# A change to a kernel

A Trainium2 kernel in raw Bass. Each change is traced through the code before it is run; then its result is given, and at the end why.

## The inputs

From the reference program:

~~~python
kernel_name = 'mk_seq_postln_d1_jaxref_r4_e1f632'
~~~

The reference program's inputs, by name, type and shape:

~~~text
L0_attn_X: float32 [8, 1024, 256]
L0_attn_W_Q: float32 [256, 256]
L0_attn_W_K: float32 [256, 256]
L0_attn_W_V: float32 [256, 256]
L0_ffn_w_gate: float32 [704, 256]
L0_ffn_w_up: float32 [704, 256]
L0_ffn_w_down: float32 [256, 704]
~~~

## The kernel

This version passes the check below. Parts that the changes do not touch are left out, as marked.

~~~python
from contextlib import ExitStack
import concourse.bass as bass
from concourse import mybir
F32 = mybir.dt.float32
F32R = mybir.dt.float32r
I32 = mybir.dt.int32
ALU = mybir.AluOpType
ACT = mybir.ActivationFunctionType
AX_X = mybir.AxisListType.X
NB = 8
L = 1024
D = 256
F = 704
P = 128
QB = 16
NT = L // P
TILES = NB * NT
DH = D // P
CW = 512
FC = 6
# ... lines 21 to 23 left out
GAMMA = 0.9
# ... lines 25 to 32 left out
X_STEP = {1: 0, 5: 1}
# ... lines 34 to 37 left out
class Batch:
    def __init__(self, b, reg=None):
        self.b, self.reg = b, reg
    def lin(self, k, c):
        return k * self.b + c if self.reg is None else self.reg * k + (k + c)
    def odd(self, plus=0):
        return (self.b + plus) % 2 if self.reg is None else (self.reg + (1 + plus)) % 2
    def has_next(self):
        return self.reg is not None or 0 <= self.b < NB - 1
class Tile:
    def __init__(self, batch, j, lag):
        self.batch, self.off, self.lag = batch, j - lag, lag
        self.slot = (j - lag) % NT
    def n(self, k=1, c=0):
        return self.batch.lin(NT * k, k * self.off + c)
    def ok(self):
        return self.batch.reg is not None or 0 <= NT * self.batch.b + self.off < TILES
# ... lines 55 to 62 stand in the diff
        def sb(name, shape, dt=F32):
            return ctx.enter_context(nc.sbuf_tensor(name, shape, dt))
        def ps(name, shape):
            return ctx.enter_context(nc.psum_tensor(name, shape, F32))
        def sem(name):
            return ctx.enter_context(nc.semaphore(name))
        wqkv_h = sb("wqkv_h", [P, DH, 3 * D], F32R)
        wqkv_l = sb("wqkv_l", [P, DH, 3 * D], F32R)
# ... lines 71 to 74 left out
        k_h = sb("k_h", [P, 2 * DH * L], F32R)
        k_l = sb("k_l", [P, 2 * DH * L], F32R)
        v_h = sb("v_h", [P, 2 * NT * D], F32R)
        v_l = sb("v_l", [P, 2 * NT * D], F32R)
        q_h = sb("q_h", [P, 2, DH, CW], F32R)
        q_l = sb("q_l", [P, 2, DH, CW], F32R)
        xt_h = sb("xt_h", [P, DH, CW], F32R)
        xt_l = sb("xt_l", [P, DH, CW], F32R)
        pt_h = sb("pt_h", [P, NT, P], F32R)
        pt_l = sb("pt_l", [P, NT, P], F32R)
        xqt_h = sb("xqt_h", [P, DH, P], F32R)
        xqt_l = sb("xqt_l", [P, DH, P], F32R)
        ht_h = sb("ht_h", [P, FC, P], F32R)
        ht_l = sb("ht_l", [P, FC, P], F32R)
# ... lines 89 to 95 stand in the diff
        rot_b = sb("rot_b", [P, 2, CW])
        r1 = sb("r1", [P, D])
        x1 = sb("x1", [P, 4, D])
# ... lines 99 to 120 left out
        ps_s = ps("ps_s", [P, 2, CW])
        ps_t = ps("ps_t", [P, 2, 4, P])
        ps_g = ps("ps_g", [P, 2, CW])
# ... lines 124 to 135 stand in the diff
        pt_done = sem("pt_done")
        o_done = sem("o_done")
        xqt_done = sem("xqt_done")
# ... lines 139 to 145 stand in the diff
        wt_done = sem("wt_done")
        exp_done = sem("exp_done")
        pth_done = sem("pth_done")
        xqth_done = sem("xqth_done")
        hth_done = sem("hth_done")
        xth_done = sem("xth_done")
        tanh_done = sem("tanh_done")
        kqh_done = sem("kqh_done")
# ... lines 154 to 156 left out
        wqkvh_done = sem("wqkvh_done")
# ... lines 158 to 160 left out
        ptl_done = sem("ptl_done")
# ... lines 162 to 193 left out
        xtl_done = sem("xtl_done")
        vl_done = sem("vl_done")
        rotmul_done = sem("rotmul_done")
        wqkvl_done = sem("wqkvl_done")
# ... lines 198 to 201 left out
        rot_done = sem("rot_done")
        kql_done = sem("kql_done")
# ... lines 204 to 230 left out
        def values_chunk(batch, j):
            return V_STEP.get(j) if batch.has_next() else None
        def projecting(batch, j):
            return rotation(batch, j) is not None or values_chunk(batch, j) is not None
        WR = FC + 2
        WG = FC + 3
        x1_flat = x1[:].rearrange("p a n -> p (a n)")
# ... lines 238 to 243 stand in the diff
        def w_rows(n):
            return LAST if n == FC - 1 else P
        def w_values(n):
            return w_buffers[n][0:w_rows(n), 0:2 * D if n < FC else F]
        def w_magnitude(n):
            return w_magnitudes[n % 2][0:w_rows(n), 0:2 * D if n < FC else F]
        def w_scale(n):
            return w_scales[n % 3][0:w_rows(n), :, 0:(2 * D if n < FC else F) // QB]
        def w_bank(g):
            return (ps_o if g < 5 and g % 2 == 0 else ps_y)[:].rearrange("p (a n) -> p a n", a=4)
        def w_bank_free(g):
# ... lines 255 to 266 stand in the diff
                return dram[bass.ds(tile.n(), 1)].rearrange("o p d -> (o p) d")
            def load_weights(n):
                if n in w_load_after:
                    sp.wait_ge(wt_done, w_load_after[n])
                if n < FC:
                    for g, w in enumerate((wg, wu)):
                        sp.dma_start(w_values(n)[:, g * D:(g + 1) * D], w[n * P:n * P + w_rows(n), :])\
                            .then_inc(w_arrived[n], 16)
                else:
# ... lines 276 to 293 stand in the diff
                t = Tile(batch, j, 0)
                if t.ok():
# ... lines 296 to 304 stand in the diff
                if j == 5 and batch.has_next():
                    wait(sp, rotmul_done, batch.lin(8, 8 + 4))
                    sp.dma_start(rope_t[:], rope[1]).then_inc(rope_in, 16)
                t = Tile(batch, j, LAG)
                if t.ok():
                    wait(sp, y2_done, t.n(1, 1))
                    sp.dma_start(tile_of(out_tiles, t), yout[:]).then_inc(out_stored, 16)
            def after_step(j):
                if j == 0:
                    for n in range(FC, WR):
                        load_weights(n)
            run_batches(sp, step, after_step)
# ... lines 317 to 328 stand in the diff
                for i, src in enumerate(sources):
# ... lines 330 to 338 stand in the diff
                    product(ps_g[:, m, :],
                            [(wqkv_h[:, a, cols], wqkv_l[:, a, cols], xt_h[:, a, :], xt_l[:, a, :])
                             for a in range(DH)], done if m == 1 else None)
            def values(bank):
                for n in range(4):
                    rows = slice(n * P, (n + 1) * P)
                    product(bank[:, n // 2, (n % 2) * D:(n % 2 + 1) * D],
                            [(xt_h[:, a, rows], xt_l[:, a, rows], wqkv_h[:, a, 2 * D:], wqkv_l[:, a, 2 * D:])
                             for a in range(DH)], v_done if n == 3 else None)
            def weight_transposes(g):
                if g < FC:
                    pe.wait_ge(wquant_done, g + 1)
                    sources = [w_values(g)[:, m * P:(m + 1) * P] for m in range(4)]
                else:
                    pe.wait_ge(wquant_done, WR)
                    sources = [h[:, a, c * P:(c + 1) * P] for c in (2 * (g - FC), 2 * (g - FC) + 1) for a in range(2)]
# ... lines 355 to 382 stand in the diff
                cols = slice((j % 4) * P, (j % 4 + 1) * P)
                product(ps_s[:, kc, :],
                        [(q_h[:, j // 4, a, cols], q_l[:, j // 4, a, cols], key(k_h, a, kc), key(k_l, a, kc))
                         for a in range(DH)], s_done if kc == 1 else None)
            def gate_up(r):
                for g in range(2):
                    cols = slice(r * FH, (r + 1) * FH)
                    product(ps_g[:, g, 0:FH],
                            [(xqt_h[:, a, :], xqt_l[:, a, :], wgu_h[:, a, g, cols], wgu_l[:, a, g, cols])
                             for a in range(DH)], gu_done if g == 1 else None)
            def step(batch, j):
# ... lines 394 to 401 stand in the diff
                rot, c_v = rotation(batch, j), values_chunk(batch, j)
                if now.ok():
                    wait(pe, kql_done, batch.lin(4, 3 + j // 4))
# ... lines 405 to 408 left out
                if rot is not None or c_v is not None:
                    wait(pe, h_done, dn.n(2, 2))
                    if not dn.ok():
                        pe.wait_ge(rotmul_done, 6)
                        pe.wait_ge(vl_done, 2)
# ... lines 414 to 431 stand in the diff
                    if isinstance(gu.n(), int) and gu.n() == 0:
                        pe.wait_ge(wtl_done, WG)
# ... lines 434 to 448 stand in the diff
                    if rot is not None:
                        wait(pe, rotmul_done, batch.lin(8, 8 * rot[2] + 2 * rot[3] + 2))
                    if c_v is not None:
                        wait(pe, vl_done, batch.lin(2, 2 + c_v + 1))
                    gate_up(0)
                if fin.ok():
# ... lines 455 to 458 left out
                    product(ps_y[:, 0:D], [(ht_h[:, n, :], ht_l[:, n, :], wd_h[:, n, :], wd_l[:, n, :])
                                           for n in range(FC)], y_done)
                if dn.ok():
# ... lines 462 to 469 stand in the diff
                    wait(pe, h_done, gu.n(2, 1))
                    gate_up(1)
            def after_step(j):
                for g in {0: (3, 4), 1: range(5, WG)}.get(j, ()):
                    weight_transposes(g)
# ... lines 475 to 493 stand in the diff
                if n >= 2:
                    act.wait_ge(wgrid_done, n - 1)
                nc.scalar.activation(w_magnitude(n), w_values(n), ACT.Abs, scale=MAGIC).then_inc(wabs_done, 1)
            def weight_high(g):
                act.wait_ge(wt_done, g + 1)
                if g < FC:
                    r = w_rows(g)
                    dst = wgu_h[:, :, :, g * P:g * P + r].rearrange("p a g n -> p g a n")
                    src = w_bank(g).rearrange("p (g a) n -> p g a n", g=2)[:, :, :, 0:r]
                else:
                    m = g - FC
# ... lines 505 to 524 stand in the diff
            act.wait_ge(v_done, 1)
# ... lines 526 to 543 stand in the diff
                def tanh(tile, r):
                    wait(act, gu_done, tile.n(2, r + 1))
# ... lines 546 to 548 left out
                    nc.scalar.activation(th[:, r, :], ps_g[:, 0, 0:FH], ACT.Tanh, scale=0.5).then_inc(tanh_done, 1)
                if dn.ok():
                    tanh(dn, 1)
                if prev.ok():
                    wait(act, o_done, prev.n())
                    for g in range(2):
                        wait(act, pt_done, prev.n(2, g + 1))
                        nc.scalar.copy(pt_h[:, 4 * g:4 * g + 4, :], ps_t[:, g]).then_inc(pth_done, 1)
# ... lines 557 to 561 left out
                def high_of_turned():
                    which, c, on, n = turned
                    wait(act, rot_done, batch.lin(8, 8 * on + 2 * n + 2))
                    wait(act, s_done, batch.lin(NT, 4 if which == 0 and on else 0))
# ... lines 566 to 576 left out
                if c is not None:
                    wait(act, v_done, batch.lin(2, 2 + c + 1))
                    wait(act, o_done, batch.lin(NT, 0))
                    v_high(batch.odd(1), c)
                def x1_high():
                    if gu.ok():
                        wait(act, xqt_done, gu.n(1, 1))
                        wait(act, gu_done, gu.n(2, 0))
                        nc.scalar.copy(xqt_h[:], ps_xqt).then_inc(xqth_done, 1)
# ... lines 586 to 590 left out
                def exponential():
                    if now.ok():
# ... lines 593 to 595 left out
                        if j == 0 and batch.b == 0 and batch.reg is None:
                            act.wait_ge(wqkvl_done, 2)
                        nc.scalar.activation(prob[:], ps_s[:].rearrange("p a n -> p (a n)"), ACT.Exp,
                                             bias=nmax[:, now.slot % 2:now.slot % 2 + 1], scale=1.0,
                                             accum_out=esum[:, now.slot % 2:now.slot % 2 + 1])\
                            .then_inc(exp_done, 1)
                if j in X_STEP and batch.has_next():
# ... lines 603 to 611 stand in the diff
                if gu.ok():
                    tanh(gu, 0)
# ... lines 614 to 620 left out
                if dn.ok():
                    wait(act, y_done, dn.n())
                    wait(act, ht_done, dn.n(2, 1))
                    nc.scalar.copy(ht_h[:, 0:4, :], ps_t[:, 0]).then_inc(hth_done, 1)
                    wait(act, ht_done, dn.n(2, 2))
                    nc.scalar.copy(ht_h[:, 4:FC, :], ps_t[:, 1, 0:2]).then_inc(hth_done, 1)
            def after_step(j):
                if j == 0:
                    weight_high(3)
                    weight_high(4)
                    for n in range(5, WR):
                        weight_magnitude(n)
                elif j == 1:
                    for g in range(5, WG):
                        weight_high(g)
            run_batches(act, step, after_step)
        @block.vector
        def _(dve):
            tt = nc.vector.tensor_tensor
# ... lines 640 to 657 stand in the diff
            def block_scales(sc, done, sign=1):
                nc.vector.tensor_scalar(sc[:, 1, :], sc[:, 2, :], TIES_DOWN / 6.0, MIN_SCALE, ALU.mult, ALU.max)
                nc.vector.tensor_scalar(sc[:, 0, :], sc[:, 2, :], sign / 6.0, sign * MIN_SCALE, ALU.mult,
# ... lines 661 to 664 left out
            def probs_low(tile, g):
                wait(dve, pth_done, tile.n(2, g + 1))
                tt(pt_l[:, 4 * g:4 * g + 4, :], ps_t[:, g], pt_h[:, 4 * g:4 * g + 4, :].bitcast(F32),
                   ALU.subtract).then_inc(ptl_done, 1)
            def h_low(tile, g):
                lo, n = ((0, 4), (4, 2))[g]
                wait(dve, hth_done, tile.n(2, g + 1))
                tt(ht_l[:, lo:lo + n, :], ps_t[:, g, 0:n], ht_h[:, lo:lo + n, :].bitcast(F32),
                   ALU.subtract).then_inc(htl_done, 1)
            def magic(e, done):
                nc.vector.tensor_scalar(e, e, SUBNORMAL, MAGIC, ALU.max, ALU.mult).then_inc(done, 1)
            def weight_units(rounds):
                for n in rounds:
                    dve.wait_ge(w_arrived[n], 32 if n < FC else 16)
# ... lines 679 to 687 left out
                for n in rounds:
                    v, sc = w_values(n), w_scale(n)
                    dve.wait_ge(hinv_done, n + 1)
                    tt(blocks(v), blocks(v), sc[:, 1, :].unsqueeze(2).to_broadcast([v.shape[0], sc.shape[2], QB]),
                       ALU.mult).then_inc(wn_done, 1)
            def weight_grid(rounds):
                for n in rounds:
                    dve.wait_ge(wabs_done, n + 1)
                    stt(out=w_values(n), in0=w_magnitude(n), scalar=FLOOR, in1=w_values(n), op0=ALU.max,
                        op1=ALU.add).then_inc(wshift_done, 1)
                for n in rounds:
                    dve.wait_ge(wshift_done, n + 1)
                    stt(out=w_values(n), in0=w_magnitude(n), scalar=FLOOR, in1=w_values(n), op0=ALU.max,
                        op1=ALU.subtract).then_inc(wgrid_done, 1)
            def weight_low(g):
                dve.wait_ge(wth_done, g + 1)
                if g < FC:
                    r = w_rows(g)
                    dst = wgu_l[:, :, :, g * P:g * P + r].rearrange("p a g n -> p g a n")
                    hi = wgu_h[:, :, :, g * P:g * P + r].rearrange("p a g n -> p g a n")
                    src = w_bank(g).rearrange("p (g a) n -> p g a n", g=2)[:, :, :, 0:r]
                else:
                    m = g - FC
                    dst = wd_l[:, 2 * m:2 * m + 2, :].rearrange("p c (a n) -> p c a n", a=2)
# ... lines 712 to 755 stand in the diff
                now, prev, gu, dn, fin, end = (Tile(batch, j, lag) for lag in range(6))
                rot, c_v = rotation(batch, j), values_chunk(batch, j)
                def silu(tile, r):
                    wait(dve, tanh_done, tile.n(2, r + 1))
                    stt(out=th[:, r, :], in0=th[:, r, :], scalar=1.0, in1=ps_g[:, 0, 0:FH],
                        op0=ALU.add, op1=ALU.mult).then_inc(silu_done, 1)
# ... lines 762 to 765 left out
                    stt(out=h[:, tile.slot % 2, r * FH:(r + 1) * FH], in0=th[:, r, :], scalar=0.5,
                        in1=ps_g[:, 1, 0:FH], op0=ALU.mult, op1=ALU.mult).then_inc(h_done, 1)
# ... lines 768 to 770 left out
                def h_max():
                    if dn.ok():
                        wait(dve, h_done, dn.n(2, 2))
                        wait(dve, hq_done, dn.n())
                        block_max(hv, hsc, hmax_done)
                def h_scales():
                    if dn.ok():
                        wait(dve, hmax_done, dn.n(1, WR + 1))
                        block_scales(hsc, hscale_done)
                def h_reciprocals():
                    if dn.ok():
                        wait(dve, hscale_done, dn.n(1, WR + 1))
                        reciprocals(hsc, hinv_done)
# ... lines 784 to 788 left out
                def x_grid():
                    if gu.ok():
                        wait(dve, xshift_done, gu.n(1, 1))
                        stt(out=xv[:], in0=xe[:], scalar=FLOOR, in1=xv[:], op0=ALU.max, op1=ALU.subtract)\
                            .then_inc(xgrid_done, 1)
                def xqt_low():
# ... lines 795 to 805 stand in the diff
                        nc.vector.reciprocal(rinv[:], esum[:, prev.slot % 2:prev.slot % 2 + 1])\
                            .then_inc(rinv_done, 1)
# ... lines 808 to 817 left out
                def h_shift():
                    if dn.ok():
                        wait(dve, hmagic_done, dn.n(1, 1))
                        tt(hv, hv, he[:], ALU.add).then_inc(hshift_done, 1)
                if projecting(batch, j):
# ... lines 823 to 831 left out
                    if rot is not None:
                        which, c, on, n = rot
                        wait(dve, rope_in, batch.lin(32, 32 * on + 16 * (c + 1)))
                        wait(dve, k_done if which else q_done, batch.lin(2, 2 * on + c + 1))
                        wait(dve, kql_done, batch.lin(4, 4 * on + n))
# ... lines 837 to 840 left out
                    else:
                        wait(dve, vh_done, batch.lin(2, 2 + c_v + 1))
                        v_low(batch.odd(1), c_v)
                        xqt_low()
                        h_magic()
                    h_shift()
# ... lines 847 to 869 stand in the diff
                    wait(dve, o_done, prev.n(1, 1))
                    stt(out=r1[:], in0=ps_o[:, 0:D], scalar=rinv[:, 0:1], in1=xres[:],
                        op0=ALU.mult, op1=ALU.add).then_inc(r1_done, 1)
# ... lines 873 to 879 left out
                if prev.ok():
# ... lines 881 to 883 left out
                    nc.vector.tensor_scalar(ve1[:], mv1[:, 1:2], EPS, None, ALU.add).then_inc(ve1_done, 1)
                if gu.ok():
                    silu(gu, 0)
                if prev.ok():
                    wait(dve, rs1_done, prev.n(1, 1))
                    nc.vector.tensor_scalar(x1[:, prev.slot % 4, :], r1[:], mv1[:, 0:1], rs1[:, 0:1],
                                            ALU.subtract, ALU.mult).then_inc(x1_done, 1)
                if fin.ok():
                    wait(dve, y_done, fin.n(1, 1))
                    wait(dve, y2_done, fin.n())
                    tt(r2[:], ps_y[:, 0:D], x1[:, fin.slot % 4, :], ALU.add).then_inc(r2_done, 1)
# ... lines 895 to 915 left out
                if fin.ok():
                    wait(dve, mv2_done, fin.n(1, 1))
                    wait(dve, rs2_done, fin.n())
                    nc.vector.tensor_scalar(ve2[:], mv2[:, 1:2], EPS, None, ALU.add).then_inc(ve2_done, 1)
            def after_step(j):
# ... lines 921 to 927 left out
                elif j == 1:
                    for g in range(5, WG):
                        weight_low(g)
            run_batches(dve, step, after_step)
        @block.gpsimd
        def _(pool):
# ... lines 934 to 951 stand in the diff
                n = src.shape[1] // QB
                return tt(blocks(dst), blocks(src), sc[:, which, :].unsqueeze(2).to_broadcast([P, n, QB]), ALU.mult)
            def weight_values(n):
                pool.wait_ge(wgrid_done, n + 1)
# ... lines 956 to 978 stand in the diff
                now, prev, gu, dn, fin = (Tile(batch, j, lag) for lag in range(5))
                rot = rotation(batch, j)
                turned = rotation(batch, j - 1)
                hv = h[:, dn.slot % 2, 0:F]
                def h_units():
                    if dn.ok():
                        wait(pool, hinv_done, dn.n(1, WR + 1))
                        times_scale(hv, hv, hsc, 1).then_inc(hn_done, 1)
# ... lines 987 to 990 left out
                def low_of_turned():
                    which, c, on, n = turned
                    wait(pool, kqh_done, batch.lin(4, 4 * on + n + 1))
                    rotated_low(which, batch.odd(on), c)
                if projecting(batch, j):
                    if turned is not None:
                        rotate_odd()
                    h_units()
                    x_quantised()
                    if turned is not None:
# ... lines 1001 to 1009 stand in the diff
                if dn.ok():
                    wait(pool, hgrid_done, dn.n(1, 1))
                    times_scale(hv, hv, hsc, 0).then_inc(hq_done, 1)
                if prev.ok():
                    wait(pool, ve1_done, prev.n(1, 1))
                    wait(pool, x1_done, prev.n())
                    tt(rs1[:], ve1[:], mhalf[:], ALU.pow).then_inc(rs1_done, 1)
                if now.ok():
                    wait(pool, exp_done, now.n(1, 1))
                    lo = L - P - P * j
                    tt(prob[:], prob[:], decay_t[:, lo:lo + L], ALU.mult).then_inc(decayed, 1)
# ... lines 1021 to 1024 left out
                if fin.ok():
                    wait(pool, ve2_done, fin.n(1, 1))
                    wait(pool, y2_done, fin.n())
                    tt(rs2[:], ve2[:], mhalf[:], ALU.pow).then_inc(rs2_done, 1)
# ... lines 1029 to 1037 left out
def tables():
# ... lines 1039 to 1042 left out
    decay = np.power(f(GAMMA), np.abs(p - c + (L - P)).astype(f)).astype(f)
# ... lines 1044 to 1051 left out
    rope = np.stack([cos * scale, sin * scale, cos * down, sin * down], 0).astype(f)
    rope = rope.reshape(4, 2, CW, half).transpose(1, 3, 0, 2)
    return decay, np.ascontiguousarray(rope), np.eye(P, dtype=f)
def kernel(L0_attn_X, L0_attn_W_Q, L0_attn_W_K, L0_attn_W_V, L0_ffn_w_gate, L0_ffn_w_up, L0_ffn_w_down):
    import numpy as np
    import concourse.bacc as bacc
    from concourse.bass_utils import run_bass_kernel_spmd
    def even_then_odd(w):
        w = np.asarray(w)
        return np.ascontiguousarray(np.concatenate([w[:, 0::2], w[:, 1::2]], axis=1))
# ... lines 1062 to 1067 stand in the diff
        "w_gate": np.ascontiguousarray(L0_ffn_w_gate),
        "w_up": np.ascontiguousarray(L0_ffn_w_up),
        "w_down": np.ascontiguousarray(L0_ffn_w_down),
        "decay": decay,
        "rope": rope,
# ... lines 1073 to 1081 left out
~~~

## The check

Each version is built for the chip and then run in the instruction-level simulator with its race detector on. The run must end, and the outputs must be finite and agree with the reference within bounds. A version can fail by a data race, a semaphore race, a deadlock, NaN or inf, wrong values, a read of memory that it has not written, or a refusal by the build. The simulator fills memory that was never written with NaN and refuses most reads of bytes that still belong to an earlier tile.

## Change 1, to the kernel above

~~~diff
--- before.py
+++ after.py
@@ -55,8 +55,8 @@
 def wait(eng, sem, value):
     if not isinstance(value, int) or value > 0:
         eng.wait_ge(sem, value)
-def build(nc, x, wq, wk, wv, wg, wu, wd, decay, rope, ident_in, out):
-    x_pairs = x.rearrange("b (n a p) d -> (b n) p a d", a=2, p=P)
+def build(nc, x, xt, wq, wk, wv, wg, wu, wd, decay, rope, ident_in, out):
+    x_chunks = xt.rearrange("q (a p) n -> q p a n", p=P)
     x_tiles = x.rearrange("b (n p) d -> (b n) p d", p=P)
     out_tiles = out.rearrange("b (n p) d -> (b n) p d", p=P)
     with ExitStack() as ctx:
@@ -89,7 +89,7 @@
         ident = sb("ident_sb", [P, P])
         decay_t = sb("decay_t", [P, DTW])
         rope_t = sb("rope_t", [P, 4, CW])
-        xin = sb("xin", [P, 2, 2, D])
+        xin = sb("xin", [P, DH, CW])
         xres = sb("xres", [P, D])
         prob = sb("prob", [P, L])
         rot_a = sb("rot_a", [P, 2, CW])
@@ -124,12 +124,12 @@
         ps_o = ps("ps_o", [P, CW])
         ps_y = ps("ps_y", [P, CW])
         ps_xqt = ps_y[:, D:2 * D].rearrange("p (h n) -> p h n", h=DH)
-        xin_in = [sem("xin_in0"), sem("xin_in1")]
+        xin_in = sem("xin_in")
         xres_in = sem("xres_in")
         rope_in = sem("rope_in")
         ident_arrived = sem("ident_arrived")
         decay_arrived = sem("decay_arrived")
-        wqkv_arrived = sem("wqkv_arrived")
+        wqkv_arrived = [sem("wk_arrived"), sem("wq_arrived"), sem("wv_arrived")]
         w_arrived = [sem("w_arrived%d" % n) for n in range(FC + 2)]
         out_stored = sem("out_stored")
         s_done = sem("s_done")
@@ -139,7 +139,6 @@
         gu_done = sem("gu_done")
         ht_done = sem("ht_done")
         y_done = sem("y_done")
-        xt_done = sem("xt_done")
         k_done = sem("k_done")
         q_done = sem("q_done")
         v_done = sem("v_done")
@@ -238,6 +237,8 @@
         th_flat = th[:].rearrange("p a n -> p (a n)")
         w_buffers = [decay_t[:, 0:2 * D], decay_t[:, 2 * D:4 * D], x1_flat[:, 0:2 * D], h[:, 0, 0:F], h[:, 1, 0:F],
                      x1_flat[:, 2 * D:4 * D], h[:, 0, 0:F], h[:, 1, 0:F]]
+        rot_buffers = (rot_a[:], rot_b[:])
+        rot_borrowed = (prob[:].rearrange("p (a n) -> p a n", a=2), h[:, :, 0:CW])
         w_load_after = {FC: 4, FC + 1: 5}
         w_magnitudes = [he[:], th_flat]
         w_scales = [hsc[:]] + [t[:, 0:3 * (F // QB)].rearrange("p (a n) -> p a n", a=3) for t in (r2, yout)]
@@ -255,12 +256,12 @@
             return g if g > 5 else g - 1
         @block.sync
         def _(sp):
-            def load_pair(pair_q, at, value_sem):
-                sp.dma_start(xin[:, pair_q % 2], at).then_inc(value_sem, 16)
-            def pair_src(batch, q):
+            def load_chunk(batch, q):
                 if batch.reg is None:
-                    return x_pairs[batch.lin(4, q)]
-                return x_pairs[bass.ds(batch.lin(4, q), 1)].rearrange("o p a d -> (o p) a d")
+                    src = x_chunks[batch.lin(2, q)]
+                else:
+                    src = x_chunks[bass.ds(batch.lin(2, q), 1)].rearrange("o p a n -> (o p) a n")
+                sp.dma_start(xin[:], src).then_inc(xin_in, 16)
             def tile_of(dram, tile):
                 if tile.batch.reg is None:
                     return dram[tile.n()]
@@ -276,18 +277,19 @@
                     a = n - FC
                     sp.dma_start(w_values(n), wd[a * P:(a + 1) * P, :]).then_inc(w_arrived[n], 16)
             sp.dma_start(ident[:], ident_in).then_inc(ident_arrived, 16)
-            load_pair(0, x_pairs[0], xin_in[0])
-            load_pair(1, x_pairs[1], xin_in[1])
+            load_chunk(Batch(0), 0)
             sp.dma_start(rope_t[:], rope[0]).then_inc(rope_in, 16)
             load_weights(0)
             load_weights(1)
-            for q in range(2, 4):
-                sp.wait_ge(xt_done, q - 1)
-                load_pair(q, x_pairs[q], xin_in[q % 2])
-            for n in range(2, FC):
-                load_weights(n)
+            sp.wait_ge(xtl_done, 1)
+            load_chunk(Batch(0), 1)
+            load_weights(2)
+            load_weights(5)
             sp.wait_ge(rotmul_done, 4)
             sp.dma_start(rope_t[:], rope[1]).then_inc(rope_in, 16)
+            sp.wait_ge(rot_done, 4)
+            load_weights(3)
+            load_weights(4)
             sp.wait_ge(wt_done, 2)
             sp.dma_start(decay_t[:], decay).then_inc(decay_arrived, 16)
             def step(batch, j):
@@ -296,9 +298,8 @@
                     wait(sp, r1_done, t.n())
                     sp.dma_start(xres[:], tile_of(x_tiles, t)).then_inc(xres_in, 16)
                 if j in (0, 2) and batch.has_next():
-                    for q in (j, j + 1):
-                        wait(sp, xt_done, batch.lin(4, 4 + q - 1))
-                        load_pair(q, pair_src(batch, 4 + q), xin_in[q % 2])
+                    wait(sp, xtl_done, batch.lin(2, 2 + j // 2))
+                    load_chunk(batch, 2 + j // 2)
                 if j == 1 and batch.has_next():
                     wait(sp, rotmul_done, batch.lin(8, 8))
                     sp.dma_start(rope_t[:], rope[0]).then_inc(rope_in, 16)
@@ -317,12 +318,12 @@
             sp.wait_ge(out_stored, 16 * TILES)
         @block.tensor
         def _(pe):
-            def product(dst, terms, last_inc):
+            def product(dst, terms, last_inc, start=True, stop=True):
                 n = len(terms)
                 for i, (a_h, a_l, b_h, b_l) in enumerate(terms):
-                    pe.matmul(dst, a_h, b_h, start=(i == 0), stop=False)
+                    pe.matmul(dst, a_h, b_h, start=(start and i == 0), stop=False)
                     pe.matmul(dst, a_h, b_l, start=False, stop=False)
-                    mm = pe.matmul(dst, a_l, b_h, start=False, stop=(i == n - 1))
+                    mm = pe.matmul(dst, a_l, b_h, start=False, stop=(stop and i == n - 1))
                 if last_inc is not None:
                     mm.then_inc(last_inc, 1)
             def transposes(dst, sources, done):
@@ -330,9 +331,6 @@
                     r = src.shape[0]
                     mm = pe.transpose(dst[:, i, 0:r], src, ident[0:r, 0:r])
                 mm.then_inc(done, 1)
-            def x_transposes(q):
-                transposes(ps_t[:, q % 2], [xin[:, q % 2, a, hh * P:(hh + 1) * P] for hh in range(DH) for a in range(2)],
-                           xt_done)
             def project(which, done):
                 for m in range(2):
                     cols = slice(which * D + m * P, which * D + (m + 1) * P)
@@ -355,28 +353,21 @@
                 if w_bank_free(g) > 0:
                     pe.wait_ge(wtl_done, w_bank_free(g))
                 transposes(w_bank(g), sources, wt_done)
-            pe.wait_ge(ident_arrived, 16)
-            for q in range(2):
-                pe.wait_ge(xin_in[q], 16)
-                x_transposes(q)
             pe.wait_ge(wqkvl_done, 1)
-            pe.wait_ge(xtl_done, 2)
+            pe.wait_ge(xtl_done, 1)
             project(1, k_done)
             pe.wait_ge(wqkvl_done, 2)
             values(ps_s)
             pe.wait_ge(rotmul_done, 2)
             project(0, q_done)
-            for q in range(2, 4):
-                pe.wait_ge(xin_in[q % 2], 32)
-                x_transposes(q)
-            pe.wait_ge(xtl_done, 4)
+            pe.wait_ge(xtl_done, 2)
             pe.wait_ge(vl_done, 1)
             values(ps_s)
-            weight_transposes(0)
-            weight_transposes(1)
             pe.wait_ge(rotmul_done, 4)
             project(1, k_done)
-            weight_transposes(2)
+            pe.wait_ge(ident_arrived, 16)
+            for g in range(3):
+                weight_transposes(g)
             def scores(batch, j, kc):
                 def key(t, a, kc):
                     return t[:, bass.ds(batch.odd() * (DH * L) + (a * L + kc * CW), CW)]
@@ -394,8 +385,6 @@
                 now, prev, gu, dn, fin = (Tile(batch, j, lag) for lag in range(5))
                 if prev.ok():
                     wait(pe, decayed, prev.n(1, 1))
-                    if j - 1 in X_STEP and batch.has_next():
-                        wait(pe, xtl_done, batch.lin(4, 4 + 2 * X_STEP[j - 1] + 2))
                     for g in range(2):
                         wait(pe, htl_done, fin.n(2, g + 1))
                         transposes(ps_t[:, g], [prob[:, n * P:(n + 1) * P] for n in range(4 * g, 4 * g + 4)], pt_done)
@@ -414,18 +403,13 @@
                         wait(pe, rotmul_done, 8 if j else 6)
                 if rot is not None:
                     which, c, on, _ = rot
-                    wait(pe, xtl_done, batch.lin(4, 4 * on + 2 * c + 2))
+                    wait(pe, xtl_done, batch.lin(2, 2 * on + c + 1))
                     project(which, k_done if which else q_done)
                 if c_v is not None:
-                    wait(pe, xtl_done, batch.lin(4, 4 + 2 * c_v + 2))
+                    wait(pe, xtl_done, batch.lin(2, 2 + c_v + 1))
                     values(ps_g)
                 if now.ok():
                     scores(batch, j, 1)
-                if j in X_STEP and batch.has_next():
-                    for q in (2 * X_STEP[j], 2 * X_STEP[j] + 1):
-                        wait(pe, ptl_done, prev.n(2, q % 2 + 1))
-                        wait(pe, xin_in[q % 2], batch.lin(32, 32 + 16 * (q // 2 + 1)))
-                        x_transposes(q)
                 if gu.ok():
                     wait(pe, xq_done, gu.n(1, 1))
                     wait(pe, r2_done, fin.n())
@@ -434,15 +418,18 @@
                     transposes(ps_xqt, [xv[:, a * P:(a + 1) * P] for a in range(DH)], xqt_done)
                 if prev.ok():
                     vb = -1 if j == 0 else 0
-                    wait(pe, ptl_done, prev.n(2, 2))
+                    wait(pe, ptl_done, prev.n(2, 1))
                     wait(pe, vl_done, batch.lin(2, 2 * vb + 2))
                     wait(pe, r1_done, prev.n())
                     if isinstance(prev.n(), int) and prev.n() == 0:
                         pe.wait_ge(wtl_done, 5)
                     def val(t, n):
                         return t[:, bass.ds(batch.odd(vb) * (NT * D) + n * D, D)]
-                    product(ps_o[:, 0:D], [(pt_h[:, n, :], pt_l[:, n, :], val(v_h, n), val(v_l, n))
-                                           for n in range(NT)], o_done)
+                    def over_keys(tiles):
+                        return [(pt_h[:, n, :], pt_l[:, n, :], val(v_h, n), val(v_l, n)) for n in tiles]
+                    product(ps_o[:, 0:D], over_keys(range(NT // 2)), None, stop=False)
+                    wait(pe, ptl_done, prev.n(2, 2))
+                    product(ps_o[:, 0:D], over_keys(range(NT // 2, NT)), o_done, start=False)
                 if gu.ok():
                     wait(pe, xqtl_done, gu.n(1, 1))
                     wait(pe, h_done, gu.n(2, 0))
@@ -462,8 +449,6 @@
                     wait(pe, hq_done, dn.n(1, 1))
                     if prev.ok():
                         wait(pe, ptl_done, prev.n(2, 2))
-                    if j in X_STEP and batch.has_next():
-                        wait(pe, xtl_done, batch.lin(4, 4 + 2 * X_STEP[j] + 2))
                     transposes(ps_t[:, 0], [h[:, dn.slot % 2, n * P:(n + 1) * P] for n in range(4)], ht_done)
                     transposes(ps_t[:, 1], [h[:, dn.slot % 2, n * P:(n + 1) * P] for n in range(4, FC)], ht_done)
                 if gu.ok():
@@ -475,19 +460,18 @@
             run_batches(pe, step, after_step)
         @block.scalar
         def _(act):
-            def xt_high(q):
-                dst = xt_h[:, :, (q % 2) * D:(q % 2 + 1) * D].rearrange("p h (a n) -> p h a n", a=2)
-                nc.scalar.copy(dst, ps_t[:, q % 2].rearrange("p (h a) n -> p h a n", h=DH)).then_inc(xth_done, 1)
+            def xt_high():
+                nc.scalar.copy(xt_h[:], xin[:]).then_inc(xth_done, 1)
             def v_high(odd, c):
                 nc.scalar.copy(v_h[:, bass.ds(odd * (NT * D) + c * 4 * D, 4 * D)],
                                ps_g[:].rearrange("p a n -> p (a n)")).then_inc(vh_done, 1)
-            def rotated_high(which, odd, c):
+            def rotated_high(which, odd, c, src=rot_buffers[0]):
                 if which:
                     for a in range(DH):
                         ins = nc.scalar.copy(k_h[:, bass.ds(odd * (DH * L) + (a * L + c * CW), CW)],
-                                             rot_a[:, a, :])
+                                             src[:, a, :])
                 else:
-                    ins = nc.scalar.copy(q_h[:, c], rot_a[:])
+                    ins = nc.scalar.copy(q_h[:, c], src)
                 ins.then_inc(kqh_done, 1)
             def weight_magnitude(n):
                 act.wait_ge(wn_done, n + 1)
@@ -505,20 +489,20 @@
                     dst = wd_h[:, 2 * m:2 * m + 2, :].rearrange("p c (a n) -> p c a n", a=2)
                     src = w_bank(g).rearrange("p (c a) n -> p c a n", c=2)
                 nc.scalar.copy(dst, src).then_inc(wth_done, 1)
-            def first_rotated(n, which, c):
+            def first_rotated(n, which, c, src=rot_buffers[0]):
                 act.wait_ge(rot_done, 2 * n)
-                rotated_high(which, 0, c)
+                rotated_high(which, 0, c, src)
             for n, (w, dst) in enumerate(((wk, prob[:, 0:2 * D]), (wq, prob[:, 2 * D:4 * D]),
                                           (wv, th_flat[:, 0:2 * D]))):
                 act.dma_start(dst.rearrange("p (a n) -> p a n", a=DH), w.rearrange("(a p) n -> p a n", p=P))\
-                    .then_inc(wqkv_arrived, 16)
-            act.wait_ge(wqkv_arrived, 48)
-            for dst, src in ((wqkv_h[:, :, D:2 * D], prob[:, 0:2 * D]), (wqkv_h[:, :, 0:D], prob[:, 2 * D:4 * D]),
-                             (wqkv_h[:, :, 2 * D:], th_flat[:, 0:2 * D])):
-                act.copy(dst, src.rearrange("p (a n) -> p a n", a=DH)).then_inc(wqkvh_done, 1)
-            for q in range(2):
-                act.wait_ge(xt_done, q + 1)
-                xt_high(q)
+                    .then_inc(wqkv_arrived[n], 16)
+            for n, (src, at) in enumerate(((prob[:, 0:2 * D], slice(D, 2 * D)), (prob[:, 2 * D:4 * D], slice(0, D)),
+                                           (th_flat[:, 0:2 * D], slice(2 * D, 3 * D)))):
+                act.wait_ge(wqkv_arrived[n], 16)
+                act.copy(wqkv_h[:, :, at], src.rearrange("p (a n) -> p a n", a=DH)).then_inc(wqkvh_done, 1)
+                if n == 0:
+                    act.wait_ge(xin_in, 16)
+                    xt_high()
             weight_magnitude(0)
             act.wait_ge(wqkvl_done, 3)
             weight_magnitude(1)
@@ -526,18 +510,17 @@
             nc.scalar.copy(v_h[:, 0:4 * D], ps_s[:].rearrange("p a n -> p (a n)")).then_inc(vh_done, 1)
             first_rotated(1, 1, 0)
             act.wait_ge(q_done, 1)
-            for q in range(2, 4):
-                act.wait_ge(xt_done, q + 1)
-                xt_high(q)
-            weight_magnitude(2)
+            act.wait_ge(xin_in, 32)
+            xt_high()
+            first_rotated(2, 0, 0, rot_borrowed[0])
             act.wait_ge(v_done, 2)
             nc.scalar.copy(v_h[:, 4 * D:8 * D], ps_s[:].rearrange("p a n -> p (a n)")).then_inc(vh_done, 1)
+            weight_magnitude(2)
             weight_high(0)
             weight_high(1)
-            first_rotated(2, 0, 0)
+            first_rotated(3, 1, 1)
+            weight_high(2)
             weight_magnitude(3)
-            weight_high(2)
-            first_rotated(3, 1, 1)
             weight_magnitude(4)
             def step(batch, j):
                 now, prev, gu, dn, _, end = (Tile(batch, j, lag) for lag in range(6))
@@ -603,9 +586,8 @@
                     c = X_STEP[j]
                     wait(act, q_done, batch.lin(2, 2 + c))
                     wait(act, v_done, batch.lin(2, 2 + c))
-                    for q in (2 * c, 2 * c + 1):
-                        wait(act, xt_done, batch.lin(4, 4 + q + 1))
-                        xt_high(q)
+                    wait(act, xin_in, batch.lin(32, 32 + 16 * (c + 1)))
+                    xt_high()
                 if not projecting(batch, j):
                     h_magnitude()
                 exponential()
@@ -640,18 +622,13 @@
             stt = nc.vector.scalar_tensor_tensor
             def blocks(t):
                 return t.rearrange("p (n k) -> p n k", k=QB)
-            def xt_low(q):
-                dst = xt_l[:, :, (q % 2) * D:(q % 2 + 1) * D].rearrange("p h (a n) -> p h a n", a=2)
-                hi = xt_h[:, :, (q % 2) * D:(q % 2 + 1) * D].rearrange("p h (a n) -> p h a n", a=2)
-                tt(dst, ps_t[:, q % 2].rearrange("p (h a) n -> p h a n", h=DH), hi.bitcast(F32), ALU.subtract)\
-                    .then_inc(xtl_done, 1)
             def v_low(odd, c):
                 at = bass.ds(odd * (NT * D) + c * 4 * D, 4 * D)
                 tt(v_l[:, at], ps_g[:].rearrange("p a n -> p (a n)"), v_h[:, at].bitcast(F32), ALU.subtract)\
                     .then_inc(vl_done, 1)
-            def rot_mul(w, i):
+            def rot_mul(w, i, dst=rot_buffers):
                 tab = rope_t[:, 2 * w + i, :].unsqueeze(1).to_broadcast([P, 2, CW])
-                tt((rot_a, rot_b)[i][:], ps_g[:], tab, ALU.mult).then_inc(rotmul_done, 1)
+                tt(dst[i], ps_g[:], tab, ALU.mult).then_inc(rotmul_done, 1)
             def block_max(src, sc, done):
                 nc.vector.tensor_reduce(sc[:, 2, :], blocks(src), AX_X, ALU.max,
                                         apply_absolute_value=True).then_inc(done, 1)
@@ -712,44 +689,51 @@
                     hi = wd_h[:, 2 * m:2 * m + 2, :].rearrange("p c (a n) -> p c a n", a=2)
                     src = w_bank(g).rearrange("p (c a) n -> p c a n", c=2)
                 tt(dst, src, hi.bitcast(F32), ALU.subtract).then_inc(wtl_done, 1)
-            def first_rotation(n, which):
+            def first_rotation(n, which, dst=rot_buffers):
                 dve.wait_ge(rope_in, 16 * (1 if n < 3 else 2))
                 dve.wait_ge(k_done if which else q_done, 2 if n == 3 else 1)
-                if n > 1:
-                    dve.wait_ge(kql_done, n - 1)
-                rot_mul(which, 0)
-                rot_mul(which, 1)
+                if n == 3:
+                    dve.wait_ge(kql_done, 1)
+                rot_mul(which, 0, dst)
+                rot_mul(which, 1, dst)
             def first_values_low(c):
                 dve.wait_ge(vh_done, c + 1)
                 at = slice(c * 4 * D, (c + 1) * 4 * D)
                 tt(v_l[:, at], ps_s[:].rearrange("p a n -> p (a n)"), v_h[:, at].bitcast(F32), ALU.subtract)\
                     .then_inc(vl_done, 1)
             nc.vector.memset(h[:, :, F:FP], 0.0).then_inc(pad_zero, 1)
-            for n, (at, src) in enumerate(((slice(D, 2 * D), prob[:, 0:2 * D]), (slice(0, D), prob[:, 2 * D:4 * D]),
-                                           (slice(2 * D, 3 * D), th_flat[:, 0:2 * D]))):
+            for n, (src, at) in enumerate(((prob[:, 0:2 * D], slice(D, 2 * D)), (prob[:, 2 * D:4 * D], slice(0, D)),
+                                           (th_flat[:, 0:2 * D], slice(2 * D, 3 * D)))):
                 dve.wait_ge(wqkvh_done, n + 1)
                 tt(wqkv_l[:, :, at], src.rearrange("p (a n) -> p a n", a=DH), wqkv_h[:, :, at].bitcast(F32),
                    ALU.subtract).then_inc(wqkvl_done, 1)
-            for q in range(2):
-                dve.wait_ge(xth_done, q + 1)
-                xt_low(q)
+                if n == 0:
+                    dve.wait_ge(xth_done, 1)
+                    tt(xt_l[:], xin[:], xt_h[:].bitcast(F32), ALU.subtract).then_inc(xtl_done, 1)
             weight_units((0, 1))
             first_rotation(1, 1)
             first_values_low(0)
+            first_rotation(2, 0, rot_borrowed)
+            dve.wait_ge(xth_done, 2)
+            tt(xt_l[:], xin[:], xt_h[:].bitcast(F32), ALU.subtract).then_inc(xtl_done, 1)
             weight_grid((0, 1))
-            for q in range(2, 4):
-                dve.wait_ge(xth_done, q + 1)
-                xt_low(q)
             weight_units((2,))
-            first_rotation(2, 0)
             first_values_low(1)
+            first_rotation(3, 1)
+            dve.wait_ge(rotmul_done, 6)
+            tt(rot_a[:, 0, :], rot_a[:, 0, :], rot_b[:, 1, :], ALU.subtract).then_inc(rot_done, 1)
+            tt(rot_a[:, 1, :], rot_a[:, 1, :], rot_b[:, 0, :], ALU.add).then_inc(rot_done, 1)
             weight_grid((2,))
+            dve.wait_ge(kqh_done, 3)
+            for a in range(DH):
+                at = slice(a * L + CW, a * L + 2 * CW)
+                ins = tt(k_l[:, at], rot_a[:, a, :], k_h[:, at].bitcast(F32), ALU.subtract)
+            ins.then_inc(kql_done, 1)
             weight_low(0)
             weight_low(1)
             weight_units((3,))
-            first_rotation(3, 1)
+            weight_low(2)
             weight_grid((3,))
-            weight_low(2)
             weight_units((4,))
             weight_grid((4,))
             def step(batch, j):
@@ -795,11 +779,6 @@
                     if gu.ok():
                         wait(dve, xqth_done, gu.n(1, 1))
                         tt(xqt_l[:], ps_xqt, xqt_h[:].bitcast(F32), ALU.subtract).then_inc(xqtl_done, 1)
-                def next_x_low(i):
-                    if j in X_STEP and batch.has_next():
-                        q = 2 * X_STEP[j] + i
-                        wait(dve, xth_done, batch.lin(4, 4 + q + 1))
-                        xt_low(q)
                 def row_max():
                     if prev.ok():
                         wait(dve, exp_done, prev.n(1, 1))
@@ -847,23 +826,21 @@
                     row_max()
                 else:
                     x_shift()
+                    h_max()
+                    x_grid()
+                    h_scales()
                     if prev.ok():
                         probs_low(prev, 0)
-                    x_grid()
+                    h_reciprocals()
                     if prev.ok():
                         probs_low(prev, 1)
-                    h_max()
-                    h_scales()
-                    h_reciprocals()
                     xqt_low()
                     row_max()
-                    next_x_low(0)
                     h_magic()
                     h_shift()
                     if dn.ok():
                         wait(dve, hshift_done, dn.n(1, 1))
                         tt(hv, hv, he[:], ALU.subtract).then_inc(hgrid_done, 1)
-                    next_x_low(1)
                 if prev.ok():
                     wait(dve, rinv_done, prev.n(1, 1))
                     wait(dve, xres_in, prev.n(16, 16))
@@ -934,18 +911,18 @@
             tt = nc.gpsimd.tensor_tensor
             def blocks(t):
                 return t.rearrange("p (n k) -> p n k", k=QB)
-            def rotate_even(n):
+            def rotate_even(n, bufs=rot_buffers):
                 wait(pool, rotmul_done, n)
-                tt(rot_a[:, 0, :], rot_a[:, 0, :], rot_b[:, 1, :], ALU.subtract).then_inc(rot_done, 1)
-            def rotate_odd():
-                tt(rot_a[:, 1, :], rot_a[:, 1, :], rot_b[:, 0, :], ALU.add).then_inc(rot_done, 1)
-            def rotated_low(which, odd, c):
+                tt(bufs[0][:, 0, :], bufs[0][:, 0, :], bufs[1][:, 1, :], ALU.subtract).then_inc(rot_done, 1)
+            def rotate_odd(bufs=rot_buffers):
+                tt(bufs[0][:, 1, :], bufs[0][:, 1, :], bufs[1][:, 0, :], ALU.add).then_inc(rot_done, 1)
+            def rotated_low(which, odd, c, src=rot_buffers[0]):
                 if which:
                     for a in range(DH):
                         at = bass.ds(odd * (DH * L) + (a * L + c * CW), CW)
-                        ins = tt(k_l[:, at], rot_a[:, a, :], k_h[:, at].bitcast(F32), ALU.subtract)
+                        ins = tt(k_l[:, at], src[:, a, :], k_h[:, at].bitcast(F32), ALU.subtract)
                 else:
-                    ins = tt(q_l[:, c], rot_a[:], q_h[:, c].bitcast(F32), ALU.subtract)
+                    ins = tt(q_l[:, c], src, q_h[:, c].bitcast(F32), ALU.subtract)
                 ins.then_inc(kql_done, 1)
             nc.gpsimd.memset(mhalf[:], -0.5).then_inc(mhalf_set, 1)
             def times_scale(dst, src, sc, which):
@@ -956,23 +933,17 @@
                 v, sc = w_values(n), w_scale(n)
                 tt(blocks(v), blocks(v), sc[:, 0, :].unsqueeze(2).to_broadcast([v.shape[0], sc.shape[2], QB]),
                    ALU.mult).then_inc(wquant_done, 1)
-            def first_low(n, which, c):
-                pool.wait_ge(kqh_done, n)
-                rotated_low(which, 0, c)
             rotate_even(2)
             rotate_odd()
-            first_low(1, 1, 0)
+            pool.wait_ge(kqh_done, 1)
+            rotated_low(1, 0, 0)
+            rotate_even(4, rot_borrowed)
+            rotate_odd(rot_borrowed)
             weight_values(0)
-            weight_values(1)
-            rotate_even(4)
-            rotate_odd()
-            first_low(2, 0, 0)
-            weight_values(2)
-            rotate_even(6)
-            rotate_odd()
-            first_low(3, 1, 1)
-            weight_values(3)
-            weight_values(4)
+            pool.wait_ge(kqh_done, 2)
+            rotated_low(0, 0, 0, rot_borrowed[0])
+            for n in range(1, 5):
+                weight_values(n)
             pool.wait_ge(mhalf_set, 1)
             pool.wait_ge(decay_arrived, 16)
             def step(batch, j):
@@ -1001,9 +972,12 @@
                         low_of_turned()
                 else:
                     x_quantised()
+                    h_units()
                     if turned is not None:
                         rotate_odd()
-                    h_units()
+                if j in X_STEP and batch.has_next():
+                    wait(pool, xth_done, batch.lin(2, 2 + X_STEP[j] + 1))
+                    tt(xt_l[:], xin[:], xt_h[:].bitcast(F32), ALU.subtract).then_inc(xtl_done, 1)
                 if dn.ok() and projecting(batch, j):
                     wait(pool, hshift_done, dn.n(1, 1))
                     tt(hv, hv, he[:], ALU.subtract).then_inc(hgrid_done, 1)
@@ -1062,6 +1036,7 @@
     decay, rope, ident = tables()
     arrays = {
         "x": np.ascontiguousarray(L0_attn_X),
+        "x_t": np.ascontiguousarray(np.asarray(L0_attn_X).reshape(NB * L // CW, CW, D).transpose(0, 2, 1)),
         "w_q": even_then_odd(L0_attn_W_Q),
         "w_k": even_then_odd(L0_attn_W_K),
         "w_v": np.ascontiguousarray(L0_attn_W_V),
~~~

### Trace

1. Hunks in order.
   - `build` gains `xt`; `x_chunks` replaces `x_pairs`.
   - `xin` becomes `[P, DH, CW]`.
   - `xin_in` becomes one semaphore, `wqkv_arrived` three; `xt_done` goes.
   - `rot_buffers` and `rot_borrowed` are new (`prob`, and `h[:, :, 0:CW]`).
   - SP: chunk loads replace pair loads; weight loads 3 and 4 move behind `rot_done` 4.
   - PE: `product` gains start/stop; x transposes go; the prologue is regrouped; the P·V product is split in two.
   - Act: `xt_high` copies `xin`; weight copies are interleaved with it; prologue reordered.
   - DVE: xt low parts come from `xin`; the first low part sits after weight low 0; rotation 3 is finished on DVE; step order changes.
   - Pool: borrowed rotation 2, `h_units` moved, in-step xt low part.
   - Host: `x_t` array.

2. Layout. Each `x_t` entry is [256, 512], 16 entries. `"q (a p) n -> q p a n"` gives [128, 2, 512], the shape of `xin`. Bytes per partition stay 4096 (2·2·256·4 before, 2·512·4 now). Host transposition gives d by token, which is what `xt_h[:, a, :]` holds. Closed.

3. Can a reload of `xin` overtake its readers? Chunk 1 is loaded after `sp.wait_ge(xtl_done, 1)`. The DVE subtract that gives 1 waited for `xth_done` 1, so both readers are finished and `xin_in` had reached 16. In batch 0, j=0 waits for `xtl_done` 2 and loads chunk 2; j=2 waits for 3 and loads chunk 3. Batch 3 waits for 8, then 9. Act waits for `xin_in` 48 and 64 in batch 0, one load in flight each time. Batch 6, the last with a successor, loads chunks 14 and 15. Closed by the `xtl_done` waits.

4. Weights against the first PE products. Act copies in the order wk (n=0, columns D:2D), wq (n=1, 0:D), wv (n=2, 2D:3D), and only after `act.wait_ge(wqkv_arrived[n], 16)` for each. DVE follows with `dve.wait_ge(wqkvh_done, n + 1)` and raises `wqkvl_done` to 1, 2, 3 for k, q, v. The xt low part is now inside the loop under `if n == 0:`, so `xtl_done` 1 is raised after the k part and before the q and v parts.

5. PE then runs `pe.wait_ge(wqkvl_done, 1)`, `pe.wait_ge(xtl_done, 1)`, `project(1, k_done)`. Those columns are D:2D, so the k product is covered. Next: `pe.wait_ge(wqkvl_done, 2)` and `values(ps_s)`. What does `values` read? Its terms are `wqkv_h[:, a, 2 * D:]` and `wqkv_l[:, a, 2 * D:]`, which are the v columns. Count 2 covers k and q only. The v columns of `wqkv_l` come with count 3, and those of `wqkv_h` with `wqkvh_done` 3.

6. Is that order supplied elsewhere? Before the change PE waited for `xtl_done` 2, and DVE issued its xt low parts after all three weight subtracts, so that wait carried the v part. Now `xtl_done` 1 follows only weight subtract 0. The later wait `rotmul_done` 2 would imply it, because DVE issues rotation 1 after the whole loop, but that wait stands behind `values(ps_s)`. `values` holds no wait, and the PE prologue is printed throughout. The overview page of the Trainium skill says that the engines run in parallel and synchronise only through semaphores. The Act and DVE writes of the v columns are therefore unordered with the PE reads: a data race.

7. Would the bytes also be unwritten at that moment? Between `xtl_done` 1 and the first `values` matmul PE runs 12 matmuls of 512 columns for k, while DVE has two 512-element subtracts left, if wv has landed. The third weight DMA has its own semaphore and may come late, in which case the read would find unwritten bytes. On an ordinary schedule the bytes are probably there, and the missing order remains.

8. Rotation 2 in borrowed buffers. `prob` was last read by the DVE weight subtracts; Act's copies precede those through `wqkvh_done`. The pad memset covers F:FP of `h`, and the borrowed span is 0:512, so they are disjoint. Loads 3 and 4 into `h` wait for `rot_done` 4, by which point both Pool reads of the borrowed `h` are finished. Closed.

9. Can `rot_done` 4 be met by DVE's new increments? DVE issues them after `first_values_low(1)`, which waits for `vh_done` 2. Act raises that after `first_rotated(2, 0, 0, rot_borrowed[0])`, which itself waited for `rot_done` 4. The first four are Pool's alone. Closed.

10. Can DVE's `kql_done` increment pass Pool's second? DVE waits for `kqh_done` 3. Act reaches it after `weight_high(1)`, hence `wt_done` 2, hence `wquant_done` 2 from `weight_values(1)`, which Pool issues behind `rotated_low(0, 0, 0, rot_borrowed[0])`. Each Q7 core finishes its share of one instruction before it starts the next, as the GPSIMD page of the Trainium skill says, so the second increment precedes. Closed.

11. Prologue cycle? Act's `first_rotated(2)` needs `rotmul_done` 4, from DVE after `q_done` 1, which PE gives after `rotmul_done` 2. PE's second `values` needs `xtl_done` 2 and `vl_done` 1, both before any DVE wait on `vh_done` 2. `weight_transposes(2)` needs a weight low part that DVE gives after `kqh_done` 3, and that needs only `wt_done` 2. No cycle.

12. Split P·V. The first half has start on key tile 0 and `stop=False`; the second has `start=False`. The PE work between them is nothing but a wait, and the bits of the `ps_o` bank are untouched. `pt_h` is rewritten only after `o_done`. Closed.

13. Step order. X_STEP steps took the DVE `else` branch before (`next_x_low` stood there). Pool now waits in them for `xth_done`, whose Act copy needs `q_done`, `v_done` and `xin_in`, and the printed Act work ahead of it needs only Pool work issued earlier in the step (`x_quantised`). `h_units` ahead of `rotate_odd` needs `hinv_done`; DVE reaches that through `probs_low(prev, 0)`, fed by Act copies ahead of the turned copy. Some Act and DVE lines are left out; the printed ones show no cycle. The Pool operands are all SBUF, so legal.

14. Weighing: the one fault is in the prologue, the first `values(ps_s)` reading v weights with only `wqkvl_done` 2 behind it. The missing edge exists on every schedule; an actual read of unwritten bytes depends on when wv arrives. The forecast is a data race on the v columns of `wqkv_h`/`wqkv_l`, reported before any output is compared.

Verdict before the run: it fails with a data race (chance of passing: 5 in 100).

### Result

The version failed with a data race.

~~~text
RaceCondition: Single-core race (core 0)
WRITE(wqkv_h) without proper synchronization with prior op READ(wqkv_h) which is PE instruction #21, but this WRITE is only synchronized with PE instructions through #0.
Prior Instruction I-320 :  PE Matmult out=[dt.float32@ps_s_set+256:[[1024, 128], [1, 256]]] in=[dt.float32r@wqkv_h_set+512:[[1536, 128], [1, 256]], dt.float32r@xt_l_set+128:[[1024, 128], [1, 128]]] start_tensor_calc=False stop_tensor_calc=False tile_size=(128, 128) tile_position=(0, 0) 
Current Instruction I-3650 : ACT TensorCopy wait:S[wv_arrived]>=16 out=[dt.float32r@wqkv_h_set+512:[[1536, 128], [768, 2], [1, 256]]] in=[dt.float32@th_set:[[704, 128], [1, 512]]]  update:S[wqkvh_done]++1
~~~

## Trying a fix

Steps 5 and 6 found this. PE #21, after twelve k matmuls, is the ninth of `values(ps_s)`, reading `wqkv_h` from column 512; the unsynchronised write, I-3650, is Act's v copy behind `wv_arrived`. PE must wait for `wqkvl_done` 3, which covers both v halves.

~~~diff
--- before.py
+++ after.py
@@ -357,5 +357,5 @@
             pe.wait_ge(xtl_done, 1)
             project(1, k_done)
-            pe.wait_ge(wqkvl_done, 2)
+            pe.wait_ge(wqkvl_done, 3)
             values(ps_s)
             pe.wait_ge(rotmul_done, 2)
~~~

Count 3 follows DVE's v subtract, which itself waited for `wqkvh_done` 3, so both v halves precede `values(ps_s)`; `project(0, q_done)` stays covered. The wait closes no cycle: the Act and DVE weight loops need only DMA arrivals and each other, never PE. The remaining risk is a second fault hidden behind this early race, most likely in the reordered steps, where some Act, DVE and Pool lines are left out. Passing is likely. Chance of passing: 87 in 100.

The patched version passed the check.

The run confirms that waiting for count 3 cures the fault and that no second fault shows in the simulator; the patched version was not run on a chip. The order added is no more than needed. It takes back only the start of `values(ps_s)` before the v columns are split, which was the fault; the k product still waits only for its own weights and the xt parts, and the rest of the change stays. The reordered step hunks were not tested alone, so none is proven separately.

## Why change 1 failed

The deciding rule comes from the message: a write must be synchronised with another engine's earlier read of the same bytes. Here the order needed is the reverse, with the v columns complete before PE reads them. Before the change `xtl_done` 2 supplied it, because DVE issued both xt low parts after all three weight subtracts. A chip could be harmed too: by the overview page engines synchronise only through semaphores, so PE could multiply weights not yet written.

The trace in hindsight. The forecast was right, for the right cause; steps 5 and 6 decided it. Step 7 is false in "On an ordinary schedule the bytes are probably there": in this run the message lists PE's read as prior to Act's write, so the bytes were not yet there. Step 11 is false in "that needs only `wt_done` 2": `first_rotated(3, 1, 1)` also waits for `rot_done` 6 (2·3), which DVE raises earlier, so its finding of no cycle stands. Step 13 is too narrow in "needs only Pool work issued earlier in the step": the `pt_done` that Act waits for also rests on `decayed`, which Pool raises one step earlier, so its finding stands. Step 13 also rested partly on left-out Act and DVE lines. The patched version differs from the failing one only in the wait, so the doubts of steps 8 to 13 did not fail it in the simulator.

To carry over. When a change moves a producer earlier in its engine's queue, recheck each consumer that waited on its semaphore for work formerly issued before it; here `values` needs v, the third count of `wqkvl_done`.
